# Last batch's router logits computed token-major on the tensor engine, its lower planes moved to the scalar engine, and plain layouts for the second expert's index lists

A Trainium2 kernel in raw Bass, reviewed for correctness before it was run.

## The reference

~~~python
import numpy as np
import jax
import jax.numpy as jnp
def _softmax(x, axis=-1):
    return jax.nn.softmax(x, axis=axis)
def _gelu(x):
    return jax.nn.gelu(x, approximate=True)
def _silu(x):
    return jax.nn.silu(x)
def _sigmoid(x):
    return jax.nn.sigmoid(x)
def _layernorm(x, axis=-1, eps=1e-05):
    m = jnp.mean(x, axis=axis, keepdims=True)
    v = jnp.var(x, axis=axis, keepdims=True)
    return (x - m) / jnp.sqrt(v + eps)
def _scatter_add(tgt, idx, src, axis=0):
    return tgt.at[idx].add(src)
def _segment_sum(src, seg, n):
    return jax.ops.segment_sum(src, seg, n)
kernel_name = 'mk_adaln_ffn_d1_seqx_r2_54912a'
def setup_inputs(seed: int=0):
    np.random.seed(seed)
    _w = jnp.asarray
    def _rec_inputs():
        import jax
        import jax.numpy as jnp
        _rk = jax.random.key(seed)
        x = -7.109e-05 + 0.9999 * jax.random.normal(jax.random.fold_in(_rk, 1), (8, 512, 512), jnp.float32)
        _lenS = 512 - jax.random.randint(jax.random.fold_in(_rk, 7), (8,), 0, max(1, 512 // 4) + 1, jnp.int32)
        _lenS2 = 512 - jax.random.randint(jax.random.fold_in(_rk, 8), (8,), 0, max(1, 512 // 4) + 1, jnp.int32)
        cond_512 = 0.0061147 + 1.02565 * jax.random.normal(jax.random.fold_in(_rk, 11), (8, 256), jnp.float32)
        return (x, cond_512)
    x, cond_512 = _rec_inputs()
    def _L0_cond_setup():
        import jax, jax.numpy as jnp
        import numpy as np
        W_DIM = 256
        CLAMP = 256.0
        key = jax.random.key(seed)
        ks = jax.random.split(key, 6)
        B, L, C = (8, 4096, 512)
        return {'x': jax.random.normal(ks[0], (B, L, C), dtype=jnp.float32), 'w': jax.random.normal(ks[1], (B, W_DIM), dtype=jnp.float32), 'weight': jax.random.normal(ks[2], (C, C), dtype=jnp.float32), 'bias': jax.random.normal(ks[3], (C,), dtype=jnp.float32), 'affine_w': jax.random.normal(ks[4], (C, W_DIM), dtype=jnp.float32), 'affine_b': jnp.ones((C,), dtype=jnp.float32)}
    _L0_cond_all = _L0_cond_setup()
    _L0_cond_in = {k: v for k, v in _L0_cond_all.items() if k in ('weight', 'bias', 'affine_w', 'affine_b')}
    del _L0_cond_all
    def _L0_ffn_setup():
        import jax, jax.numpy as jnp
        import numpy as np
        from math import ceil
        CAPACITY_FACTOR = 2.0
        MIN_CAPACITY = 4
        key = jax.random.key(seed)
        ks = jax.random.split(key, 4)
        B, S, D, Di, E = (4, 1024, 512, 2048, 8)
        x = jax.random.normal(ks[0], (B, S, D), dtype=jnp.float32)
        Wr = jax.random.normal(ks[1], (D, E), dtype=jnp.float32) * D ** (-0.5)
        W1 = jax.random.normal(ks[2], (E, D, Di), dtype=jnp.float32) * D ** (-0.5)
        b1 = jnp.zeros((E, Di), dtype=jnp.float32)
        W2 = jax.random.normal(ks[3], (E, Di, D), dtype=jnp.float32) * Di ** (-0.5)
        b2 = jnp.zeros((E, D), dtype=jnp.float32)
        return {'x': x, 'Wr': Wr, 'W1': W1, 'b1': b1, 'W2': W2, 'b2': b2}
    _L0_ffn_all = _L0_ffn_setup()
    _L0_ffn_in = {k: v for k, v in _L0_ffn_all.items() if k in ('Wr', 'W1', 'b1', 'W2', 'b2')}
    del _L0_ffn_all
    return {'x': x, 'cond_512': cond_512, 'L0_cond_weight': _L0_cond_in['weight'], 'L0_cond_bias': _L0_cond_in['bias'], 'L0_cond_affine_w': _L0_cond_in['affine_w'], 'L0_cond_affine_b': _L0_cond_in['affine_b'], 'L0_ffn_Wr': _L0_ffn_in['Wr'], 'L0_ffn_W1': _L0_ffn_in['W1'], 'L0_ffn_b1': _L0_ffn_in['b1'], 'L0_ffn_W2': _L0_ffn_in['W2'], 'L0_ffn_b2': _L0_ffn_in['b2']}
def reference(x, cond_512, L0_cond_weight, L0_cond_bias, L0_cond_affine_w, L0_cond_affine_b, L0_ffn_Wr, L0_ffn_W1, L0_ffn_b1, L0_ffn_W2, L0_ffn_b2):
    import jax
    import jax.numpy as jnp
    def _L0_cond_ref(x, w, weight, bias, affine_w, affine_b):
        import jax, jax.numpy as jnp
        import numpy as np
        W_DIM = 256
        CLAMP = 256.0
        B, L, C = x.shape
        gain = 1.0 / np.sqrt(W_DIM).astype(np.float32)
        styles = w @ (affine_w * gain).T + affine_b
        ws = weight[None, :, :] * styles[:, None, :]
        dcoefs = jax.lax.rsqrt(jnp.sum(ws * ws, axis=2) + 1e-08)
        xm = x * styles[:, None, :]
        y = jnp.einsum('blc,oc->blo', xm, weight)
        y = y * dcoefs[:, None, :]
        y = jnp.clip(y + bias, -CLAMP, CLAMP)
        return y
    def _L0_ffn_ref(x, Wr, W1, b1, W2, b2):
        import jax, jax.numpy as jnp
        import numpy as np
        from math import ceil
        CAPACITY_FACTOR = 2.0
        MIN_CAPACITY = 4
        B, S, D = x.shape
        E = Wr.shape[1]
        N = B * S
        k = max(MIN_CAPACITY, ceil(N * CAPACITY_FACTOR / E))
        xt = x.reshape(N, D)
        scores = jax.nn.softmax(xt @ Wr, axis=-1)
        G, idx = jax.lax.top_k(scores.T, k)
        X_in = xt[idx]
        h = jax.nn.gelu(jnp.einsum('ekd,edh->ekh', X_in, W1) + b1[:, None, :], approximate=False)
        X_e = jnp.einsum('ekh,ehd->ekd', h, W2) + b2[:, None, :]
        contrib = (G[..., None] * X_e).reshape(E * k, D)
        out = jnp.zeros((N, D), dtype=x.dtype).at[idx.reshape(-1)].add(contrib)
        return out.reshape(B, S, D)
    x = x + _L0_ffn_ref(_L0_cond_ref(x, cond_512, L0_cond_weight, L0_cond_bias, L0_cond_affine_w, L0_cond_affine_b), L0_ffn_Wr, L0_ffn_W1, L0_ffn_b1, L0_ffn_W2, L0_ffn_b2)
    return x
_drawn_inputs = setup_inputs
def setup_inputs(seed=0):
    import zlib
    import numpy as np
    out = dict(_drawn_inputs(seed))
    spreads = {'L0_cond_affine_b': (1.0, 0.2), 'L0_ffn_b1': (0.0, 0.272), 'L0_ffn_b2': (0.0, 0.1)}
    factors = {}
    for name, (base, spread) in spreads.items():
        noise = np.random.default_rng([zlib.crc32(name.encode()), seed]).standard_normal(out[name].shape)
        drawn = base * np.exp(spread * noise) if base else spread * noise
        out[name] = jnp.asarray(drawn.astype(out[name].dtype))
    for name, factor in factors.items():
        out[name] = (out[name] * factor).astype(out[name].dtype)
    return out
~~~

## The kernel before

This version passed the check below.

Parts that the change does not touch are left out, as marked.

~~~python
import concourse.bass as bass
from concourse import mybir
from contextlib import ExitStack
def adaln_moe_kernel(nc, xT, x, condT, WT, biasT, affWT, affbT, WrT, W1, b1T, W2, b2, out):
    f32 = mybir.dt.float32
    f32r = mybir.dt.float32r
    bf16 = mybir.dt.bfloat16
    i32 = mybir.dt.int32
    u32 = mybir.dt.uint32
    u16 = mybir.dt.uint16
    ALU = mybir.AluOpType
    ACT = mybir.ActivationFunctionType
    AX = mybir.AxisListType
    NB = 8
    NT = 32
    E = 8
    K = 1024
    NJ = 16
    NBLK = 2 * NJ
    NX = E - 1
    CLAMP = 256.0
    y_d = nc.dram_tensor("y_rows", (NT * 128, 1024), u16, kind="Internal").ap()
    tab_d = [nc.dram_tensor(f"slots{e}", (K, 2), i32, kind="Internal").ap() for e in range(2, E)]
    ctx = ExitStack()
    with ctx:
        def sb(name, shape, dt):
            return ctx.enter_context(nc.sbuf_tensor(name, shape, dt))
        def sem(name):
            return ctx.enter_context(nc.semaphore(name))
        KB = 1024
# ... lines 31 to 34 left out
        XT = at("XT", 0, [128, 7, 2, 2, 512], f32r)
        RG = at("RG", 56, [128, 2, 3584], f32r)
        RAW = at("RAW", 84, [128, 3, 4, 256], f32)
        ST = at("ST", 96, [128, 4, 256], f32)
        PU = at("PU", 100, [128, 4, 512], f32)
        H = at("H", 108, [128, 16, 1024], f32)
        XR = at("XR", 108, [128, 4, 1024], u16)
        XU = at("XU", 116, [128, 4, 8, 128], u16)
        XF = at("XF", 124, [128, 2, 512], f32)
# ... lines 44 to 46 left out
        WK = at("WK", 0, [128, 14, 2, 512], f32r)
        HK = at("HK", 108, [128, 16, 2, 512], f32r)
# ... lines 49 to 54 left out
        HS = at("HS", 148, [128, 3, 2, 512], f32r)
        HF = at("HF", 160, [128, 2, 512], f32)
        OB = at("OB", 164, [128, 4, 512], f32)
        BG0 = at("BG0", 132, [128, 4, 512], f32)
        XC = at("XC", 0, [128, 2, 2, 4, 512], f32r)
        YH = at("YH", 32, [128, 4, 512], f32r)
        YL = at("YL", 40, [128, 4, 512], f32r)
        WSQ = at("WSQ", 48, [128, 4, 512], f32)
        WHL = at("WHL", 56, [128, 2, 4, 512], f32r)
        YT = [at("YT0", 128, [128, 4, 512], f32), at("YT1", 136, [128, 4, 512], f32)]
        WTraw = at("WTraw", 144, [128, 4, 512], f32)[:, :, :]
        AWT = at("AWT", 152, [128, 2, 512], f32)[:, :, :]
        XB = [at(f"XB{i}", 156 + 8 * i, [128, 4, 512], f32)[:, :, :] for i in range(2)]
        B2 = sb("B2", [128, 2, 512], f32)
        RH = sb("RH", [128, 5, NT, 8], bf16)
        HM = sb("HM", [128, NT, 8], bf16)
        S = sb("S", [128, NT, E], f32)
        S2 = sb("S2", [128, 256], f32)
        slot = sb("slot", [128, NT, E], u32)
        VS = sb("VS", [128, NT, E, 2], i32)
        IG = sb("IG", [128, E - 2, 8, 2], u32)
        ident = sb("ident", [128, 128], f32)
        io128 = sb("io128", [128, 128], f32)
        BO = sb("BO", [128, 128], bf16)
        TRI = sb("TRI", [128, 128], bf16)
        b1 = sb("b1", [128, E * NJ], f32)
        idx = sb("idx", [128, 2, 8], u32)
        G = sb("G", [128, 2, 8], f32)
# ... lines 83 to 89 left out
        IR = sb("IR", [128, 128], f32r)
        RW = sb("RW", [128, 4, 2 * E], f32r)
        L1 = sb("L1", [2 * E, 512], f32)
        PS = sb("PS", [2 * E, E], f32)
        BOS = sb("BOS", [128, 128], bf16)
        KCB = sb("KCB", [128, 3], bf16)
# ... lines 96 to 105 left out
        SC = OB[:, :, :].rearrange("p c n -> p (c n)")
# ... lines 107 to 112 left out
        XW = XF[:, :, :].rearrange("p a n -> p (a n)")
# ... lines 114 to 135 left out
        TT = early([11, 8], i32)
        C0 = early([8], i32)
        CN = early([8, 8], i32)
# ... lines 139 to 145 left out
        ON = early([128], bf16)
        OS = early([128], bf16)
        DT = early([128], bf16)
# ... lines 149 to 154 left out
        OHT = OH0[:, :, :, :].rearrange("p q k n -> p q (k n)").rearrange("p q (n k) -> p q n k", k=8)
        V = sb("V", [128, 5, 2, NT], bf16)
# ... lines 157 to 159 left out
        PC, PB, PD, PA = 0, 1, 2, 3
        BBt = ctx.enter_context(nc.psum_tensor("BBt", [128, 4, 512], f32))
        Pt = ctx.enter_context(nc.psum_tensor("Pt", [128, 4, 512], f32))
        BB = [BBt[:, i, :] for i in range(4)]
        TB, IB = Pt[:, 0, :], Pt[:, 1, :]
        AB = [Pt[:, 2, :], Pt[:, 3, :]]
# ... lines 166 to 169 left out
        YP = [WSQ[:, :, :].rearrange("p c n -> p (c n)").bitcast(u16).rearrange("p (t k n) -> p t k n", t=4, k=8),
# ... lines 171 to 183 left out
        PROD = {1: (1, 1), 2: (2, 2), 3: (6, 0), 4: (0, 6), 5: (3, 4), 6: (4, 5), 7: (5, 3)}
# ... lines 185 to 190 left out
        XFB = XF[:, :, :].rearrange("p a (b n) -> p (a b) n", b=2)
# ... lines 192 to 429 left out
        def _(eng):
# ... lines 431 to 504 left out
            def scatter(k, e, c, src):
                eng.wait_ge(s_ob, k + 1)
                eng.indirect_dma_start(
                    out[:, :], bass.IndirectOffsetOnAxis(token(e, c), 0),
                    src, None,
                    compute_op=ALU.add).then_inc(s_sc, 16)
            for i in range(4):
                eng.wait_ge(s_yd[i], 16 * 8)
# ... lines 513 to 538 left out
        def _(eng):
# ... lines 540 to 546 left out
            def evac(b, o):
                eng.wait_ge(s_cp, 4 * b + o + 1)
                if b >= 2:
                    eng.wait_ge(s_yl, 4 * (b - 1))
                eng.activation(YT[b % 2][:, o, :], BB[o][:, :], ACT.Identity,
                               scale=dco[:, o, b:b + 1], bias=biasc[:, o:o + 1]).then_inc(s_ce, 1)
            def y_hi(b, c):
                if b and c == 0:
                    eng.wait_ge(s_rp, b)
                eng.wait_ge(s_cl, 4 * b + c + 1)
                eng.activation(YH[:, c, :], YT[b % 2][:, c, :], ACT.Copy).then_inc(s_yh, 1)
            def upper(b, c):
                if b >= 2 and c == 0:
                    for t in range(4):
                        eng.wait_ge(s_rt[t], 16 * (b - 1))
                eng.wait_ge(s_cl, 4 * b + c + 1)
                eng.activation(planes(b, 0, c), words(b, c)[:, :, :, 1], ACT.Copy).then_inc(s_pu, 1)
            def l1(b):
                eng.wait_ge(s_rp, b + 1)
                if b:
                    eng.wait_ge(s_lt, b)
                eng.activation(L1[:, :], (TB, IB)[b % 2][0:2 * E, :], ACT.Copy).then_inc(s_l1, 1)
            def exps(b):
                eng.wait_ge(s_lg, b + 1)
                eng.activation(ex[:, :, :], lg[:, :, :], ACT.Exp).then_inc(s_ex, 1)
            for c in range(4):
                eng.wait_ge(s_wt[c], 16)
                eng.activation(wt(0, c), WTraw[:, c, :], ACT.Copy).then_inc(s_wth, 1)
                eng.wait_ge(s_sty, c + 1)
                eng.wait_ge(s_x0[c], 16)
# ... lines 577 to 580 left out
            eng.wait_ge(s_c["small"], 16)
            eng.activation(RW[:, :, 0:E], wr[:, :, :], ACT.Copy).then_inc(s_wr, 1)
            eng.wait_ge(s_id, 1)
            eng.activation(IR[:, :], ident[:, :], ACT.Copy).then_inc(s_idr, 1)
            eng.wait_ge(s_dvv, 1)
            eng.activation(dsq[:, :, :], dv[:, :, :], ACT.Sqrt).then_inc(s_dsq, 1)
# ... lines 587 to 593 left out
                evac(b, 1)
                if b:
                    l1(b - 1)
                if 0 < b < NB - 1:
                    xm_hi(b + 1, (0, 1))
                evac(b, 2)
                if b == 0:
                    evac(b, 3)
                for c in range(3):
                    y_hi(b, c)
                if 0 < b < NB - 1:
                    xm_hi(b + 1, (2, 3))
                if b:
                    exps(b - 1)
                    evac(b, 3)
                y_hi(b, 3)
                upper(b, 0)
                upper(b, 1)
            l1(NB - 1)
            upper(NB - 1, 2)
            upper(NB - 1, 3)
            exps(NB - 1)
            def w1_hi(i):
                eng.wait_ge(s_raw1[i % 3], 16 * (i // 3 + 1))
                if i >= 3:
                    eng.wait_ge(s_A, i - 2)
                eng.activation(W1S[:, i % 3, 0, :], W1R[:, i % 3, :], ACT.Copy).then_inc(s_w1h, 1)
            def w2_hi(i):
                eng.wait_ge(s_raw2[i % 3], 16 * (i // 3 + 1))
                if i >= 3:
                    eng.wait_ge(s_B, i - 2)
                elif i < 3:
                    eng.wait_ge(s_cp, 4 * NB)
                eng.activation(W2S[:, i % 3, 0, :], W2R[:, i % 3, :], ACT.Copy).then_inc(s_w2h, 1)
            def x_upper(r):
                eng.wait_ge(s_xt[r % 4], 16 * (r // 4 + 1))
                if r < 10:
                    if r >= 2:
                        eng.wait_ge(s_xl, r - 1)
                else:
                    eng.wait_ge(s_xlr, (r - 8) // 2)
                if r >= 16 and (r - 8) % 8 == 0:
                    eng.wait_ge(s_hlo, 2 * (r - 8) - 16 + 6)
                eng.activation(halves(r)[:, :, 1], XU[:, r % 4, 0:4, :].rearrange("p c n -> p (c n)"),
                               ACT.Copy).then_inc(s_it, 1)
            def x_hi(n):
                eng.wait_ge(s_it, n + 1)
                eng.wait_ge(s_il, n + 1)
                t = n % 4
                eng.activation(XT0[n // 4][:, 0, :, 128 * t:128 * t + 128],
                               XF[:, n % 2, :].rearrange("p (c n) -> p c n", c=4), ACT.Copy).then_inc(s_xh, 1)
            def xp_hi(M):
                n, q = M // 4, slice(128 * (M % 4), 128 * (M % 4) + 128)
# ... lines 647 to 655 left out
                eng.activation(XT[:, 0:3, 0, :, q], XFB[:, 1:4, :].rearrange("p b (k n) -> p b k n", k=2),
                               ACT.Copy).then_inc(s_xhr, 1)
                eng.wait_ge(s_T, M + 1)
                eng.activation(XT[:, 3:7, 0, :, q], TT4[:, :, :].rearrange("p b (k n) -> p b k n", k=2),
                               ACT.Copy).then_inc(s_xht, 1)
            def hi_raw(g):
                n, u = g // 8, g + 8 * (g // 8)
# ... lines 663 to 671 left out
                else:
                    eng.wait_ge(s_P[2], g - 1)
                eng.activation(wslot(g)[:, 0, 0:3, :], RAW[:, u % 3, 1:4, :], ACT.Copy).then_inc(s_whr, 1)
            def hi_S(g):
                eng.wait_ge(s_sS, g + 1)
                if g % 8 >= 2:
                    eng.wait_ge(s_P[3], g - 1)
                eng.activation(wslot(g)[:, 0, 3:7, :], ST[:, :, :], ACT.Copy).then_inc(s_whs, 1)
            def copy_p1(g):
                eng.wait_ge(s_P[1], g + 1)
                if g:
                    eng.wait_ge(s_u3, g)
                eng.activation(P1C, (Pt, BBt)[g % 2][:, PA, :], ACT.Copy).then_inc(s_cp1, 1)
            def hidden_bias(j):
                return b1[:, NJ + j:NJ + j + 1]
# ... lines 687 to 699 left out
            def chunk_hi(jj):
# ... lines 701 to 709 left out
                eng.activation(wk(jj)[:, 0, :], RAW[:, u % 3, :, :].rearrange("p b n -> p (b n)")
                               [:, 512 * (j % 2):512 * (j % 2) + 512], ACT.Copy).then_inc(s_v2h, 1)
                eng.wait_ge(s_gdb, 8 * n + j // 2 + 1)
                eng.wait_ge(s_gca, 8 * n + j // 2 + 1)
                eng.activation(hslot(j)[:, 0, :], H[:, j, :], ACT.Copy).then_inc(s_hh, 1)
            def tail_hi(j):
                eng.wait_ge(s_hlo, 16 * (NX - 1) + j + 1)
                eng.activation(hk(j)[:, 0, :], H[:, j, 384:512], ACT.Copy).then_inc(s_th, 1)
            def gated_bias(n, t):
                e = n + 1
# ... lines 720 to 797 left out
        def _(eng):
# ... lines 799 to 804 left out
            def style(c):
                eng.wait_ge(s_sp, c + 1)
                eng.scalar_tensor_tensor(sty[:, c, :], (TB, IB, *AB)[c][:, 0:8], 1.0 / 16.0,
                                         affb[:, c:c + 1].broadcast_to([128, NB]), ALU.mult, ALU.add).then_inc(s_sty, 1)
            def xm_lo_chunk(b, c):
                eng.wait_ge(s_xmh, 4 * b + c + 1)
                eng.scalar_tensor_tensor(XC[:, b % 2, 1, c, :], XB[b % 2][:, c, :], sty[:, c, b:b + 1],
                                         asf(XC[:, b % 2, 0, c, :]), ALU.mult, ALU.subtract).then_inc(s_xml, 1)
            for c in range(4):
                eng.wait_ge(s_wt[c], 16)
                eng.wait_ge(s_wth, c + 1)
                if c == 0:
                    style(0)
                eng.tensor_tensor(wt(1, c), WTraw[:, c, :], asf(wt(0, c)), ALU.subtract).then_inc(s_wtl, 1)
                if c == 0:
                    for k in range(1, 4):
# ... lines 821 to 824 left out
                if c == 0:
                    eng.tensor_tensor(sty2[:, :, :], sty[:, :, :], sty[:, :, :], ALU.mult).then_inc(s_sty, 1)
            def xm_lo(b, cs):
                eng.wait_ge(s_x[b % 2], 16 * ((b + 1) // 2))
# ... lines 829 to 843 left out
            eng.tensor_tensor(RW[:, :, E:2 * E], wr[:, :, :], asf(RW[:, :, 0:E]),
                              ALU.subtract).then_inc(s_wr, 1)
            eng.wait_ge(s_dp, 16)
            eng.tensor_scalar(dv[:, :, :], TB[:, 0:32].rearrange("p (c b) -> p c b", c=4), 1e-8, None,
                              ALU.add).then_inc(s_dvv, 1)
            eng.wait_ge(s_dsq, 1)
            link(eng.reciprocal(dr[:, :, :], dsq[:, :, :]))
            link(eng.tensor_tensor(de[:, :, :], dv[:, :, :], dr[:, :, :], ALU.mult))
            link(eng.tensor_tensor(de[:, :, :], de[:, :, :], dr[:, :, :], ALU.mult))
            link(eng.tensor_scalar(de[:, :, :], de[:, :, :], -0.5, 1.5, ALU.mult, ALU.add))
            eng.tensor_tensor(dco[:, :, :], dr[:, :, :], de[:, :, :], ALU.mult).then_inc(s_dco, 1)
            def clip(b, o):
                eng.wait_ge(s_ce, 4 * b + o + 1)
                yv = YT[b % 2][:, o, :]
                eng.tensor_scalar(yv, yv, -CLAMP, CLAMP, ALU.max, ALU.min).then_inc(s_cl, 1)
            def y_lo(b, c):
                eng.wait_ge(s_yh, 4 * b + c + 1)
                eng.tensor_tensor(YL[:, c, :], YT[b % 2][:, c, :], asf(YH[:, c, :]),
                                  ALU.subtract).then_inc(s_yl, 1)
            def lower(b, c):
                if b >= 2 and c == 0:
                    for t in range(4):
                        eng.wait_ge(s_rt[t], 16 * (b - 1))
                eng.wait_ge(s_cl, 4 * b + c + 1)
                eng.tensor_copy(planes(b, 1, c), words(b, c)[:, :, :, 0]).then_inc(s_pl, 1)
            def softmax(q):
                eng.wait_ge(s_lt, q + 1)
                lt = AB[q % 2][:, 0:4 * E].rearrange("p (t e) -> p t e", t=4)
                link(eng.tensor_reduce(mx[:, :], lt, AX.X, ALU.max))
                if q:
                    eng.wait_ge(s_ex, q)
                eng.tensor_tensor(lg[:, :, :], lt, mx[:, :, None].broadcast_to([128, 4, E]),
                                  ALU.subtract).then_inc(s_lg, 1)
                eng.wait_ge(s_ex, q + 1)
                link(eng.tensor_reduce(sm[:, :], ex[:, :, :], AX.X, ALU.add))
                link(eng.reciprocal(rs[:, :], sm[:, :]))
                eng.tensor_tensor(S[:, 4 * q:4 * q + 4, :], ex[:, :, :],
                                  rs[:, :, None].broadcast_to([128, 4, E]), ALU.mult).then_inc(s_S, 1)
            for b in range(NB):
                clip(b, 0)
                if b:
                    lower(b - 1, 2)
                    lower(b - 1, 3)
                clip(b, 1)
                if 0 < b < NB - 1:
                    xm_lo(b + 1, (0, 1))
                clip(b, 2)
                if b == 0:
                    clip(b, 3)
                for c in range(3):
                    y_lo(b, c)
                if 0 < b < NB - 1:
                    xm_lo(b + 1, (2, 3))
                if b:
                    softmax(b - 1)
                    clip(b, 3)
                y_lo(b, 3)
                lower(b, 0)
                lower(b, 1)
            lower(NB - 1, 2)
            lower(NB - 1, 3)
            eng.tensor_copy(C0[:, :], TT[:, 0, :])
            softmax(NB - 1)
            eng.wait_ge(s_S, NB)
            link(eng.tensor_copy(S0, S[:, :, 0]))
            C0f, CNf = C0[:, :].bitcast(f32), CN[:, :, :].bitcast(f32)
            for m in range(10):
                link(eng.tensor_tensor(ge0[:, :, :], S0[:, None, :].broadcast_to([128, 7, NT]),
                                       C0f[:, 1:8, None].broadcast_to([128, 7, NT]), ALU.is_ge))
                with nc.allow_low_precision(reason="counts up to 32 are exact"):
                    eng.tensor_reduce(cnt0[:, :], ge0[:, :, :], AX.X, ALU.add).then_inc(s_cnt0, 1)
                eng.tensor_tensor(CN[:, :, :], C0[:, :, None].broadcast_to([128, 8, 8]),
                                  TT[:, m + 1:m + 2, :].broadcast_to([128, 8, 8]), ALU.bitwise_or).then_inc(s_v, 1)
                chain[0] += 1
                eng.wait_ge(s_pc0, m + 1)
                eng.wait_ge(s_v, chain[0])
                link(eng.tensor_tensor(CNf[:, 1:8, :], (IB, AB[0])[m % 2][:, 0:7, None].broadcast_to([128, 7, 8]),
                                       CNf[:, 1:8, :], ALU.min))
                link(eng.tensor_reduce(C0f, CNf.rearrange("p i j -> p j i"), AX.X, ALU.max))
            eng.tensor_scalar(mge[:, 0, :], S0, C0f[:, 0:1], None, ALU.is_gt)
            eng.tensor_scalar(mge[:, 1, :], S0, C0f[:, 0:1], None, ALU.is_equal).then_inc(s_m0, 1)
            eng.wait_ge(s_rk0, 1)
            tot, rk = AB[1][:, 0:2 * NT], AB[1][:, 2 * NT:4 * NT]
# ... lines 927 to 973 left out
            def offsets():
                eng.wait_ge(s_off, 1)
                for h in range(2):
                    q = slice(128 * h, 128 * h + 128)
                    eng.scalar_tensor_tensor(sa[:, q], sg[:, q], IB[:, h:h + 1], mg[:, q], ALU.add, ALU.mult)
                    eng.scalar_tensor_tensor(sbq[:, q], se[:, q], IB[:, 2 + h:3 + h], me[:, q],
                                             ALU.add, ALU.mult).then_inc(s_slot, 1)
            def slots():
                eng.wait_ge(s_slt, 1)
# ... lines 983 to 987 left out
                link(eng.tensor_scalar(shi0[:, :], mine, 7, None, ALU.arith_shift_right))
                eng.tensor_copy(shb[:, :], shi0[:, :])
                eng.tensor_copy(slb[:, :], slo0[:, :]).then_inc(s_sl, 1)
            def search(i):
                if 2 <= i <= 14:
                    select(i - 1)
                    count(i)
                if i == 15:
                    select(14)
                    ranks()
                if i == 16:
                    offsets()
                if i == 17:
                    slots()
            def build_rhs(e):
                if e:
                    eng.wait_ge(s_sl, 1)
                    eng.wait_ge(s_im, 4)
                eng.tensor_tensor(HM0, shb[:, None, :].broadcast_to([128, 8, NT]), io8[:, :, :],
                                  ALU.is_equal).then_inc(s_hm, 1)
                eng.wait_ge(s_V, 1)
                eng.wait_ge(s_hm, e + 1)
                eng.tensor_tensor(RH0, V[:, :, e:e + 1, :].broadcast_to([128, 5, 8, NT]),
                                  HM0[:, None, :, :].broadcast_to([128, 5, 8, NT]), ALU.mult).then_inc(s_R, 1)
            def build_oh(q):
                eng.tensor_tensor(OHT[:, q, :, :], slb[:, None, 8 * q:8 * q + 8].broadcast_to([128, 128, 8]),
                                  iot[:, :, :], ALU.is_equal).then_inc(s_oh, 1)
            def finish_idx(e):
                eng.wait_ge(s_im, 4 * e + 4)
                v = IB[:, 0:40].rearrange("p (v h) -> p h v", v=5)
                with nc.allow_low_precision(reason="token numbers below 4096 are exact"):
                    eng.tensor_reduce(idx[:, e, :], v[:, :, 0:2], AX.X, ALU.add).then_inc(s_idx, 1)
                eng.tensor_reduce(G[:, e, :], v[:, :, 2:5], AX.X, ALU.add).then_inc(s_imc, 1)
            build_rhs(0)
            for q in range(4):
                build_oh(q)
            finish_idx(0)
            def w1_lo(i):
                eng.wait_ge(s_w1h, i + 1)
                eng.tensor_tensor(W1S[:, i % 3, 1, :], W1R[:, i % 3, :], asf(W1S[:, i % 3, 0, :]),
                                  ALU.subtract).then_inc(s_w1l, 1)
            def w2_lo(i):
                eng.wait_ge(s_w2h, i + 1)
                eng.tensor_tensor(W2S[:, i % 3, 1, :], W2R[:, i % 3, :], asf(W2S[:, i % 3, 0, :]),
                                  ALU.subtract).then_inc(s_w2l, 1)
            def x_lower(r):
                eng.wait_ge(s_xt[r % 4], 16 * (r // 4 + 1))
                if r < 10:
                    if r >= 2:
                        eng.wait_ge(s_xh, r - 1)
                        eng.wait_ge(s_xl, r - 1)
                else:
                    eng.wait_ge(s_xhr, (r - 8) // 2)
                    eng.wait_ge(s_xlr, (r - 8) // 2)
# ... lines 1042 to 1044 left out
            def x_lo(n):
                eng.wait_ge(s_xh, n + 1)
                q = slice(128 * (n % 4), 128 * (n % 4) + 128)
                eng.tensor_tensor(XT0[n // 4][:, 1, :, q], XF[:, n % 2, :].rearrange("p (c n) -> p c n", c=4),
                                  asf(XT0[n // 4][:, 0, :, q]), ALU.subtract).then_inc(s_xl, 1)
            def xp_sums(M):
                eng.wait_ge(s_il, 10 + 2 * M)
# ... lines 1052 to 1057 left out
                link(eng.tensor_tensor(TT4[:, 2, :], XFB[:, 1, :], TT4[:, 1, :], ALU.subtract))
                eng.tensor_tensor(TT4[:, 3, :], XFB[:, 3, :], TT4[:, 2, :], ALU.subtract).then_inc(s_T, 1)
            def xp_lo(M):
                q = slice(128 * (M % 4), 128 * (M % 4) + 128)
                eng.wait_ge(s_xhr, M + 1)
                eng.tensor_tensor(XT[:, 0:3, 1, :, q], XFB[:, 1:4, :].rearrange("p b (k n) -> p b k n", k=2),
                                  asf(XT[:, 0:3, 0, :, q]), ALU.subtract).then_inc(s_xlr, 1)
                eng.wait_ge(s_xht, M + 1)
                eng.wait_ge(s_T, M + 1)
                eng.tensor_tensor(XT[:, 3:7, 1, :, q], TT4[:, :, :].rearrange("p b (k n) -> p b k n", k=2),
                                  asf(XT[:, 3:7, 0, :, q]), ALU.subtract).then_inc(s_xlt, 1)
            def sums(g):
                u = g + 8 * (g // 8)
# ... lines 1071 to 1077 left out
                first = chain[0]
                eng.tensor_tensor(ST[:, 0, :], r[:, 0, :], r[:, 1, :], ALU.add).then_inc(s_v, 1)
                eng.tensor_tensor(ST[:, 2, :], r[:, 0, :], r[:, 2, :], ALU.subtract)
                eng.wait_ge(s_v, first)
                link(eng.tensor_tensor(ST[:, 1, :], ST[:, 0, :], r[:, 2, :], ALU.subtract))
                eng.tensor_tensor(ST[:, 3, :], r[:, 3, :], ST[:, 1, :], ALU.subtract).then_inc(s_sS, 1)
            def lo_raw(g):
                u = g + 8 * (g // 8)
                eng.wait_ge(s_whr, g + 1)
                eng.tensor_tensor(wslot(g)[:, 1, 0:3, :], RAW[:, u % 3, 1:4, :], asf(wslot(g)[:, 0, 0:3, :]),
                                  ALU.subtract).then_inc(s_wlr, 1)
            def lo_S(g):
                eng.wait_ge(s_whs, g + 1)
                eng.wait_ge(s_sS, g + 1)
                eng.tensor_tensor(wslot(g)[:, 1, 3:7, :], ST[:, :, :], asf(wslot(g)[:, 0, 3:7, :]),
                                  ALU.subtract).then_inc(s_wls, 1)
            def banks(g):
                return (Pt, BBt)[g % 2]
            def u2(g):
                eng.wait_ge(s_cp1, g + 1)
                eng.wait_ge(s_P[6], g + 1)
                eng.tensor_tensor(U2(g), banks(g)[:, PB, :], P1C, ALU.add).then_inc(s_u2, 1)
            def u3(g):
                eng.wait_ge(s_P[7], g + 1)
                eng.tensor_tensor(U3, banks(g)[:, PB, :], P1C, ALU.add).then_inc(s_u3, 1)
            def c22_c21(g):
                eng.wait_ge(s_P[4], g + 1)
                eng.wait_ge(s_u3, g + 1)
                eng.tensor_tensor(banks(g)[:, PB:PD + 1, :], banks(g)[:, PC:PD + 1:2, :],
                                  U3[:, None, :].broadcast_to([128, 2, 512]), ALU.add).then_inc(s_cc, 1)
            def c12(g):
                eng.wait_ge(s_P[3], g + 1)
                eng.wait_ge(s_u2, g + 1)
                eng.tensor_tensor(banks(g)[:, PC, :], banks(g)[:, PC, :], U2(g), ALU.add).then_inc(s_c12, 1)
            def chunk_lo(jj):
                n, j = jj // 16, jj % 16
                u = 16 * n + 8 + j // 2
                eng.wait_ge(s_v2h, jj + 1)
                eng.tensor_tensor(wk(jj)[:, 1, :], RAW[:, u % 3, :, :].rearrange("p b n -> p (b n)")
                                  [:, 512 * (j % 2):512 * (j % 2) + 512], asf(wk(jj)[:, 0, :]),
                                  ALU.subtract).then_inc(s_v2l, 1)
                eng.wait_ge(s_hh, jj + 1)
                eng.tensor_tensor(hslot(j)[:, 1, :], H[:, j, :], asf(hslot(j)[:, 0, :]),
                                  ALU.subtract).then_inc(s_hlo, 1)
            def tail_lo(j):
                eng.wait_ge(s_th, j + 1)
                eng.tensor_tensor(hk(j)[:, 1, :], H[:, j, 384:512], asf(hk(j)[:, 0, :]),
                                  ALU.subtract).then_inc(s_tl, 1)
            def evac(n, t):
                e = n + 1
                eng.wait_ge(s_yt, 8 * n + t + 1)
                eng.wait_ge(s_bg, 4 + 8 * n + t + 1)
                eng.scalar_tensor_tensor(ob(n, t), (Pt, BBt)[t // 4][:, t % 4, :], gate(e, t),
                                         bg(n, t), ALU.mult, ALU.add).then_inc(s_ob, 1)
            def evac_add():
                eng.wait_ge(s_b2[0], 16)
                for t in range(4):
                    if t < 3:
                        eng.wait_ge(s_Bt, t + 1)
                    else:
                        eng.wait_ge(s_B, NJ)
                    eng.tensor_tensor(OB[:, t, :], BB[t][:, :], B2[:, 0, :], ALU.add).then_inc(s_ev, 1)
            def evac_mul(t):
                eng.wait_ge(s_imc, 1)
                eng.wait_ge(s_ev, t + 1)
                eng.tensor_scalar(OB[:, t, :], OB[:, t, :], G[:, 0, t:t + 1], None, ALU.mult).then_inc(s_ob, 1)
            def evac_second(t):
                if t == 0:
# ... lines 1146 to 1151 left out
                eng.scalar_tensor_tensor(OB[:, t, :], BB[t][:, :], G[:, 0, 4 + t:5 + t], BG0[:, t, :],
                                         ALU.mult, ALU.add).then_inc(s_ob, 1)
            w1_lo(0)
            w1_lo(1)
# ... lines 1156 to 1164 left out
            for i in range(NBLK):
# ... lines 1166 to 1168 left out
                eng.wait_ge(s_g, i + 1)
                eng.tensor_tensor(HS[:, i % 3, 1, :], HF[:, i % 2, :], asf(HS[:, i % 3, 0, :]),
                                  ALU.subtract).then_inc(s_hl, 1)
                search(i)
                if i == NJ + 1:
                    evac_add()
                if i == NJ + 2:
                    for t in range(4):
                        evac_mul(t)
                for t in range(4):
                    if i == x_block(t) + 1:
                        x_lo(4 + t)
                for t in range(4):
                    if i == x_block(t):
                        x_lower(4 + t)
                if i == 18:
                    build_rhs(1)
                if i in (19, 20):
                    build_oh(2 * (i - 19))
                    build_oh(2 * (i - 19) + 1)
                if i == 22:
                    finish_idx(1)
                if i >= 24 and i % 2 == 0:
                    x_lower(i - 16)
                    x_lower(i - 15)
                    xp_sums((i - 24) // 2)
                if i >= 25 and i % 2 == 1:
                    xp_lo((i - 25) // 2)
            sums(0)
            lo_raw(0)
            lo_S(0)
            for t in range(4):
                evac_second(t)
            for n in range(NX):
                for k in range(8):
                    g = 8 * n + k
                    if 0 < k < 7:
                        lo_raw(g + 1)
# ... lines 1207 to 1244 left out
        def _(eng):
# ... lines 1246 to 1274 left out
            def cond0():
                for c in range(4):
# ... lines 1277 to 1279 left out
                    for o in range(4):
# ... lines 1281 to 1283 left out
                            k = 12 * (c - 2) + 3 * o + n
                            if 0 <= k < 16:
                                demod(k)
                        if c == 3:
                            last.then_inc(s_cp, 1)
            def router(b):
                if b == 0:
                    eng.wait_ge(s_wr, 2)
                    eng.wait_ge(s_dvv, 1)
                if b >= 2:
                    eng.wait_ge(s_l1, b - 1)
                for c in range(4):
                    eng.wait_ge(s_yh, 4 * b + c + 1)
                    eng.wait_ge(s_yl, 4 * b + c + 1)
                    for n, Y in enumerate((YH, YL)):
                        last = mm((TB, IB)[b % 2][0:2 * E, :], RW[:, c, :], Y[:, c, :],
                                  start=(c == 0 and n == 0), stop=(c == 3 and n == 1))
                last.then_inc(s_rp, 1)
            def router_t(b):
                if b == 0:
                    eng.wait_ge(s_cst, 16)
                if b >= 2:
                    eng.wait_ge(s_lg, b - 1)
                eng.wait_ge(s_l1, b + 1)
                for t in range(4):
                    last = mm(AB[b % 2][:, E * t:E * t + E], L1[:, 128 * t:128 * t + 128], PS[:, :],
                              start=True, stop=True)
                last.then_inc(s_lt, 1)
            cond0()
            for b in range(1, NB):
                cond(b, 0, (0, 1, 2, 3))
                cond(b, 1, (0, 1, 2, 3))
                router(b - 1)
                cond(b, 2, (0, 1, 2, 3))
                router_t(b - 1)
                cond(b, 3, (0, 1, 2, 3))
            router(NB - 1)
            router_t(NB - 1)
            for m in range(10):
                pc = (IB, AB[0])[m % 2][:, 0:7]
                mm(pc, OS[:, :], KC0[:, :], start=True, stop=False)
                eng.wait_ge(s_cnt0, m + 1)
                mm(pc, OS[:, :], cnt0[:, :], start=False, stop=True).then_inc(s_pc0, 1)
            eng.wait_ge(s_m0, 1)
            mk = mge[:, :, :].rearrange("p k t -> p (k t)")
            mm(AB[1][:, 0:2 * NT], ON[:, :], mk, start=True, stop=True)
            mm(AB[1][:, 2 * NT:4 * NT], DT[:, :], mk, start=True, stop=True).then_inc(s_rk0, 1)
            def to_rows():
                for h in range(2):
                    last = nc.tensor.transpose(TB[:, 128 * h:128 * h + 128],
                                               S[:, 16 * h:16 * h + 16, :].rearrange("p t e -> p (t e)"),
                                               ident[:, :])
                last.then_inc(s_s2t, 1)
            def count(n):
                if n == 0:
                    eng.wait_ge(s_imc, 1)
                pc = (IB, TB)[n % 2][:, 0:3]
                mm(pc, BOS[:, :], KCB[:, :], start=True, stop=False)
                eng.wait_ge(s_cnt, n + 1)
                mm(pc, BOS[:, :], cnt[:, :], start=False, stop=True).then_inc(s_pc, 1)
            def offsets():
                eng.wait_ge(s_rr, 1)
                mm(IB[:, 0:4], TRI[:, :], r1[:, 0:4], start=True, stop=False)
                mm(IB[:, 1:4:2], BO[:, :], r1[:, 0:4:2], start=False, stop=False)
                mm(IB[:, 2:4], BO[:, :], r1[:, 0:1].broadcast_to([128, 2]), start=False, stop=False)
                mm(IB[:, 2:4], BO[:, :], r1[:, 1:2].broadcast_to([128, 2]), start=False, stop=True).then_inc(s_off, 1)
            def slots():
                for h in range(2):
# ... lines 1352 to 1355 left out
                        last = mm(TB[:, 128 * h:128 * h + 128], v[:, 128 * h:128 * h + 128], IR[:, :],
                                  start=False, stop=(n == 1))
                last.then_inc(s_slt, 1)
            def search(i):
                if 3 <= i <= 15:
                    count(i - 1)
                if i == 16:
                    offsets()
                if i == 17:
                    slots()
            def lists(e, q):
                if q == 0:
                    eng.wait_ge(s_R, e + 1)
                    if e:
                        eng.wait_ge(s_imc, e)
                eng.wait_ge(s_oh, 4 * e + q + 1)
                for k in range(8):
                    t = 8 * q + k
                    last = mm(IB[:, 0:40].rearrange("p (v h) -> p v h", v=5), OHT[:, q, :, k], RH0[:, :, :, t],
                              start=(t == 0), stop=(t == NT - 1))
                last.then_inc(s_im, 1)
            def all_lists(e):
                for q in range(4):
                    lists(e, q)
            def A(i):
                u = i // NJ
                if i % NJ == 0:
                    eng.wait_ge(s_xh, 4 * u + 4)
                    eng.wait_ge(s_xl, 4 * u + 4)
                if i >= 2:
                    eng.wait_ge(s_g, i - 1)
                eng.wait_ge(s_w1h, i + 1)
                eng.wait_ge(s_w1l, i + 1)
                for c in range(4):
                    for n, (a, d) in enumerate(((0, 0), (0, 1), (1, 0))):
                        last = mm(AB[i % 2][:, :], W1S[:, i % 3, a, 128 * c:128 * c + 128], XT0[u][:, d, c, :],
                                  start=(c == 0 and n == 0), stop=(c == 3 and n == 2))
# ... lines 1393 to 1545 left out
_OUT = (8, 512, 512)
def kernel(x, cond_512, L0_cond_weight, L0_cond_bias, L0_cond_affine_w, L0_cond_affine_b, L0_ffn_Wr,
# ... lines 1548 to 1573 left out
    args = {n: nc.dram_tensor(f"in_{n}", a.shape, f32, kind="ExternalInput").ap() for n, a in arrays.items()}
    out = nc.dram_tensor("out_0", (4096, 512), f32, kind="ExternalOutput").ap()
# ... lines 1576 to 1579 left out
~~~

## The change

The change shortens the path from the last conditioning batch to the first expert's threshold search. For batch 7, `logits()` uses Y as the stationary operand, so the router logits arrive with tokens on partitions. One vector reduction then adds the RW high and low halves, so `l1` and `router_t` are skipped for that batch. The lower u16 planes of that batch move from Vector to Scalar, and S0 is filled in two pieces so the search can start sooner. Expert 1's one-hot and value tables use contiguous HM, RH and OH0 layouts built from `io128`, while expert 0 keeps the transposed views.

~~~diff
--- before.py
+++ after.py
@@ -608,12 +608,13 @@
                     evac(b, 3)
                 y_hi(b, 3)
                 upper(b, 0)
                 upper(b, 1)
-            l1(NB - 1)
             upper(NB - 1, 2)
             upper(NB - 1, 3)
             exps(NB - 1)
+            for c in range(4):
+                eng.activation(planes(NB - 1, 1, c), words(NB - 1, c)[:, :, :, 0], ACT.Copy).then_inc(s_pl, 1)
             def w1_hi(i):
                 eng.wait_ge(s_raw1[i % 3], 16 * (i // 3 + 1))
                 if i >= 3:
                     eng.wait_ge(s_A, i - 2)
@@ -897,16 +898,28 @@
                 if b:
                     softmax(b - 1)
                     clip(b, 3)
                 y_lo(b, 3)
-                lower(b, 0)
-                lower(b, 1)
-            lower(NB - 1, 2)
-            lower(NB - 1, 3)
+                if b < NB - 1:
+                    lower(b, 0)
+                    lower(b, 1)
             eng.tensor_copy(C0[:, :], TT[:, 0, :])
-            softmax(NB - 1)
-            eng.wait_ge(s_S, NB)
-            link(eng.tensor_copy(S0, S[:, :, 0]))
+            eng.wait_ge(s_S, NB - 1)
+            eng.tensor_copy(S0[:, 0:NT - 4], S[:, 0:NT - 4, 0])
+            eng.wait_ge(s_ex, NB - 1)
+            eng.wait_ge(s_lt, NB)
+            link(eng.tensor_reduce(lg[:, :, :], Pt[:, :, 16:16 + 2 * E].rearrange("p t (h e) -> p t e h", h=2), AX.X,
+                                   ALU.add))
+            link(eng.tensor_reduce(mx[:, :], lg[:, :, :], AX.X, ALU.max))
+            eng.tensor_tensor(lg[:, :, :], lg[:, :, :], mx[:, :, None].broadcast_to([128, 4, E]),
+                              ALU.subtract).then_inc(s_lg, 1)
+            eng.wait_ge(s_ex, NB)
+            link(eng.tensor_reduce(sm[:, :], ex[:, :, :], AX.X, ALU.add))
+            link(eng.reciprocal(rs[:, :], sm[:, :]))
+            last = eng.tensor_tensor(S0[:, NT - 4:NT], ex[:, :, 0], rs[:, :], ALU.mult)
+            eng.tensor_tensor(S[:, NT - 4:NT, :], ex[:, :, :],
+                              rs[:, :, None].broadcast_to([128, 4, E]), ALU.mult).then_inc(s_S, 1)
+            link(last)
             C0f, CNf = C0[:, :].bitcast(f32), CN[:, :, :].bitcast(f32)
             for m in range(10):
                 link(eng.tensor_tensor(ge0[:, :, :], S0[:, None, :].broadcast_to([128, 7, NT]),
                                        C0f[:, 1:8, None].broadcast_to([128, 7, NT]), ALU.is_ge))
@@ -1002,26 +1015,37 @@
             def build_rhs(e):
                 if e:
                     eng.wait_ge(s_sl, 1)
                     eng.wait_ge(s_im, 4)
-                eng.tensor_tensor(HM0, shb[:, None, :].broadcast_to([128, 8, NT]), io8[:, :, :],
-                                  ALU.is_equal).then_inc(s_hm, 1)
+                    eng.tensor_tensor(HM[:, :, :], shb[:, :, None].broadcast_to([128, NT, 8]),
+                                      io128[:, None, 0:8].broadcast_to([128, NT, 8]), ALU.is_equal).then_inc(s_hm, 1)
+                else:
+                    eng.tensor_tensor(HM0, shb[:, None, :].broadcast_to([128, 8, NT]), io8[:, :, :],
+                                      ALU.is_equal).then_inc(s_hm, 1)
                 eng.wait_ge(s_V, 1)
                 eng.wait_ge(s_hm, e + 1)
-                eng.tensor_tensor(RH0, V[:, :, e:e + 1, :].broadcast_to([128, 5, 8, NT]),
-                                  HM0[:, None, :, :].broadcast_to([128, 5, 8, NT]), ALU.mult).then_inc(s_R, 1)
-            def build_oh(q):
-                eng.tensor_tensor(OHT[:, q, :, :], slb[:, None, 8 * q:8 * q + 8].broadcast_to([128, 128, 8]),
-                                  iot[:, :, :], ALU.is_equal).then_inc(s_oh, 1)
+                if e:
+                    eng.tensor_tensor(RH[:, :, :, :], V[:, :, 1, :, None].broadcast_to([128, 5, NT, 8]),
+                                      HM[:, None, :, :].broadcast_to([128, 5, NT, 8]), ALU.mult).then_inc(s_R, 1)
+                else:
+                    eng.tensor_tensor(RH0, V[:, :, 0:1, :].broadcast_to([128, 5, 8, NT]),
+                                      HM0[:, None, :, :].broadcast_to([128, 5, 8, NT]), ALU.mult).then_inc(s_R, 1)
+            def build_oh(e, q):
+                if e:
+                    eng.tensor_tensor(OH0[:, q, :, :], slb[:, 8 * q:8 * q + 8, None].broadcast_to([128, 8, 128]),
+                                      io128[:, None, :].broadcast_to([128, 8, 128]), ALU.is_equal).then_inc(s_oh, 1)
+                else:
+                    eng.tensor_tensor(OHT[:, q, :, :], slb[:, None, 8 * q:8 * q + 8].broadcast_to([128, 128, 8]),
+                                      iot[:, :, :], ALU.is_equal).then_inc(s_oh, 1)
             def finish_idx(e):
                 eng.wait_ge(s_im, 4 * e + 4)
                 v = IB[:, 0:40].rearrange("p (v h) -> p h v", v=5)
                 with nc.allow_low_precision(reason="token numbers below 4096 are exact"):
                     eng.tensor_reduce(idx[:, e, :], v[:, :, 0:2], AX.X, ALU.add).then_inc(s_idx, 1)
                 eng.tensor_reduce(G[:, e, :], v[:, :, 2:5], AX.X, ALU.add).then_inc(s_imc, 1)
             build_rhs(0)
             for q in range(4):
-                build_oh(q)
+                build_oh(0, q)
             finish_idx(0)
             def w1_lo(i):
                 eng.wait_ge(s_w1h, i + 1)
                 eng.tensor_tensor(W1S[:, i % 3, 1, :], W1R[:, i % 3, :], asf(W1S[:, i % 3, 0, :]),
@@ -1183,10 +1207,10 @@
                         x_lower(4 + t)
                 if i == 18:
                     build_rhs(1)
                 if i in (19, 20):
-                    build_oh(2 * (i - 19))
-                    build_oh(2 * (i - 19) + 1)
+                    build_oh(1, 2 * (i - 19))
+                    build_oh(1, 2 * (i - 19) + 1)
                 if i == 22:
                     finish_idx(1)
                 if i >= 24 and i % 2 == 0:
                     x_lower(i - 16)
@@ -1298,8 +1322,21 @@
                     for n, Y in enumerate((YH, YL)):
                         last = mm((TB, IB)[b % 2][0:2 * E, :], RW[:, c, :], Y[:, c, :],
                                   start=(c == 0 and n == 0), stop=(c == 3 and n == 1))
                 last.then_inc(s_rp, 1)
+            def logits():
+                b = NB - 1
+                eng.wait_ge(s_l1, b)
+                eng.wait_ge(s_lg, b)
+                for c in range(4):
+                    eng.wait_ge(s_yh, 4 * b + c + 1)
+                    for n, Y in enumerate((YH, YL)):
+                        if n:
+                            eng.wait_ge(s_yl, 4 * b + c + 1)
+                        for t in range(4):
+                            last = mm(Pt[:, t, 16:16 + 2 * E], Y[:, c, 128 * t:128 * t + 128], RW[:, c, :],
+                                      start=(c == 0 and n == 0), stop=(c == 3 and n == 1))
+                last.then_inc(s_lt, 1)
             def router_t(b):
                 if b == 0:
                     eng.wait_ge(s_cst, 16)
                 if b >= 2:
@@ -1316,10 +1353,9 @@
                 router(b - 1)
                 cond(b, 2, (0, 1, 2, 3))
                 router_t(b - 1)
                 cond(b, 3, (0, 1, 2, 3))
-            router(NB - 1)
-            router_t(NB - 1)
+            logits()
             for m in range(10):
                 pc = (IB, AB[0])[m % 2][:, 0:7]
                 mm(pc, OS[:, :], KC0[:, :], start=True, stop=False)
                 eng.wait_ge(s_cnt0, m + 1)
@@ -1370,9 +1406,10 @@
                         eng.wait_ge(s_imc, e)
                 eng.wait_ge(s_oh, 4 * e + q + 1)
                 for k in range(8):
                     t = 8 * q + k
-                    last = mm(IB[:, 0:40].rearrange("p (v h) -> p v h", v=5), OHT[:, q, :, k], RH0[:, :, :, t],
+                    hot, rhs = (OH0[:, q, k, :], RH[:, :, t, :]) if e else (OHT[:, q, :, k], RH0[:, :, :, t])
+                    last = mm(IB[:, 0:40].rearrange("p (v h) -> p v h", v=5), hot, rhs,
                               start=(t == 0), stop=(t == NT - 1))
                 last.then_inc(s_im, 1)
             def all_lists(e):
                 for q in range(4):
~~~

## The check

The check is the build for the chip, then a run in the instruction-level simulator with its race detector on. The run must end, and the outputs must be finite and agree with the reference within bounds. The ways it can end:

A. it passes
B. a data race: two accesses to the same memory (SBUF, PSUM or DRAM) that nothing orders, a PSUM bank conflict among them
C. a semaphore race: a wait that different increments can meet, or an increment or clear that is not ordered with a wait and can change what the wait sees
D. deadlock or hang: instructions wait on each other for ever, whether the build finds the cycle, the simulator stops, or the run times out
E. NaN or inf turns up in an output or on the way
F. wrong values: finite, but they differ from the reference by more than the check allows
G. a read of memory that was never written or still holds another tile's data, or an access out of bounds
H. the build refuses the kernel: no space, an operand or instruction that the hardware rules do not allow, or a check of the builder such as low-precision accumulation
I. the chip stops the program with an error

## The review, before the run

**1. Pt banks around `logits()` (highest risk).** TB, IB and AB are the four banks of Pt.

- Entry is ordered. `eng.wait_ge(s_l1, b)` with b=7 covers `l1(6)` reading TB and `l1(5)` reading IB. `eng.wait_ge(s_lg, b)` covers softmax(6) on AB[0] and softmax(5) on AB[1].
- Each bank holds one accumulation group of 8 matmuls. The start flag falls on c=0, n=0 once per bank, so no group clears another's bits.
- Exit is not ordered. Vector waits `s_lt >= 8`, then reads `Pt[:, :, 16:16 + 2 * E]`, which covers all four banks, bank 1 included.
- PE goes from the last logits matmul straight into the m=0 trip. There `pc = (IB, AB[0])[0][:, 0:7]` and `mm(pc, OS[:, :], KC0[:, :], start=True, stop=False)` has no wait in front. IB is bank 1.
- The first PE wait after `logits()` is `eng.wait_ge(s_cnt0, m + 1)`, which comes after that matmul. A PE write and a Vector read of bank 1, on all four quadrants, therefore have no order between them.
- Columns 0:7 and 16:32 are disjoint, so the values survive, and the start flag clears bits rather than data. The Trainium skill's PSUM page, however, makes the collision unit bank × 32-partition quadrant, disjoint columns included.
- The old code was safe here. `router_t(7)` waited `s_l1 >= 8`, so IB was already drained, and softmax(7) read only AB[1]. The visible code elsewhere alternates banks even for 7- or 8-column results.
- m=1 into AB[0] is safe, because it follows `s_cnt0 >= 1`, which Vector raises after its logits read.

**2. s_pl, now raised by two engines.** Vector gives 7×4 = 28: `lower(6,2)` and `lower(6,3)` still run in trip b=7. Scalar gives 4, for a total of 32. Scalar's four follow `exps(7)`, which waits `s_lg >= 8`. Vector raises that after its 28th s_pl increment, so the two sets cannot mix.

**3. Planes and YT1.** The Scalar copies follow `upper(7,0)`, which waits `s_rt[t] >= 96`, and `upper(7,3)`, which waits `s_cl >= 32`. Both the plane slot and the clipped data are ready. A later Vector write over YT1 or YP[1] must now be ordered behind Scalar's copies; the omitted addresses leave that open.

**4. Counts.**
- s_lt: 7 + 1 = 8.
- s_lg: 8. s_ex: 8. s_S: 8.
- s_rp and s_l1 now stop at 7. The visible waits need at most 7 (`y_hi(7,0)`, `logits`). An omitted wait for 8 would hang.
- No cycle: logits needs y_hi(7), y_lo(7), l1(6) and softmax(6), and none of them waits for logits.

**5. Softmax tail.** lg is rewritten after `s_ex >= 7`. The lg, mx, sm and rs steps are linked. `link(last)` attaches its increment to an instruction that is no longer the newest; `cond0` already does this when `demod(k)` follows `last`. The first S0 copy is older on the same engine. Shapes are [128,4] by [128,4].

**6. Layout and numerics of the logits.** Y·[Whi|Wlo] gives 16 columns, and `"p t (h e) -> p t e h"` sums h. Token 128t+p lands in S[:, 28+t, :] as before. Only the summation order moves. Multi-bank Vector operands already appear in `c22_c21`.

**7. Expert 1 lists.** Reuse of OH0 and RH waits `s_im >= 4`. `OH0[:, q, k, :]` and `RH[:, :, t, :]` match the builders index for index, and the output stays [128,5,8]. s_hm, s_R and s_oh counts are unchanged. This relies on `io128` being a free-dimension iota.

Least trust: the unguarded KC0 matmul into IB at m=0 against the four-bank logits read. A detector that compared only bytes would let it through.

A 0.25, B 0.59, C 0.03, D 0.05, E 0.01, F 0.03, G 0.01, H 0.02, I 0.01

Forecast: B.

## The result

The version failed with a data race.

~~~text
PsumBankConflict: PSUM bank conflict (core 0): DVE READ(Pt) and the earlier PE WRITE(Pt) both use PSUM bank 5, partitions 0-31, and nothing orders them: the earlier instruction is PE instruction #528 and engine DVE is only synchronized with PE instructions through #527. Two engines may not access one 2048-byte PSUM bank within the same 32-partition quadrant at the same time, reads included and whether or not their bytes overlap (here partitions 0-127 on PE and 0-127 on DVE): the bank is one single-ported RAM per partition and the hardware does not arbitrate. On trn2 the NEFF runs to completion and NRT reports TRAINIUM_NC_ERROR_TYPE_PSUM_COLLISION (NRT_EXEC_COMPLETED_WITH_ERR, code 1004), a colliding read can return corrupted data and a colliding Activation or DVE write is mostly dropped; measured for every pairing of a PE write, an Activation read or write and a DVE read or write in one block, clean across quadrants and across banks. Order the two with a semaphore wait, or put them on different banks. (neuron-cc's scheduler fences such pairs, in a pass concourse does not run; Tile serializes the accesses to each PSUM bank.)
Prior Instruction I-9217 :  PE Matmult out=[dt.float32@Pt_set+512:[[2048, 128], [1, 7]]] in=[dt.bfloat16@KC0_set:[[7, 128], [1, 7]], dt.bfloat16@XF_57_set+1784:[[2048, 128], [1, 128]]] start_tensor_calc=True stop_tensor_calc=False tile_size=(128, 128) tile_position=(0, 0) 
Current Instruction I-5239 : DVE TensorReduce wait:S[s_lt]>=8 out=[dt.float32@lg_set:[[32, 128], [1, 32]]] in=[dt.float32@Pt_set+16:[[2048, 128], [512, 4], [1, 8], [8, 2]]] op=AluOpType.add axis=AxisListType.X  update:S[s_v]++1
~~~

## The repair

A later version passed the same check. Against the failing version:

~~~diff
--- before.py
+++ after.py
@@ -1351,18 +1351,20 @@
                 cond(b, 0, (0, 1, 2, 3))
                 cond(b, 1, (0, 1, 2, 3))
                 router(b - 1)
                 cond(b, 2, (0, 1, 2, 3))
                 router_t(b - 1)
                 cond(b, 3, (0, 1, 2, 3))
             logits()
             for m in range(10):
                 pc = (IB, AB[0])[m % 2][:, 0:7]
+                if m == 0:
+                    eng.wait_ge(s_lg, NB)
                 mm(pc, OS[:, :], KC0[:, :], start=True, stop=False)
                 eng.wait_ge(s_cnt0, m + 1)
                 mm(pc, OS[:, :], cnt0[:, :], start=False, stop=True).then_inc(s_pc0, 1)
             eng.wait_ge(s_m0, 1)
             mk = mge[:, :, :].rearrange("p k t -> p (k t)")
             mm(AB[1][:, 0:2 * NT], ON[:, :], mk, start=True, stop=True)
             mm(AB[1][:, 2 * NT:4 * NT], DT[:, :], mk, start=True, stop=True).then_inc(s_rk0, 1)
             def to_rows():
                 for h in range(2):
~~~

## Why

**What collided.** `TB, IB = Pt[:, 0, :], Pt[:, 1, :]` and `AB` make up the four banks of Pt. The tool's write goes to `Pt_set+512`, which is element 512 of Pt's row and so the start of its second 2 KiB bank. That bank is IB, the tool's bank 5. The write is 7 columns wide, reads `KC0_set`, and has `start_tensor_calc=True stop_tensor_calc=False`. It is `mm(pc, OS[:, :], KC0[:, :], start=True, stop=False)` with `pc = (IB, AB[0])[m % 2][:, 0:7]` for an even m.

It must be m=0. The matmuls of m=2 and later come after PE has waited on `s_cnt0`. In the printed code Vector raises that semaphore only in its own search loop, which lies below the read in question.

The read is the new `eng.tensor_reduce(lg[:, :, :], Pt[:, :, 16:16 + 2 * E]...`. Its pattern `[512, 4]` steps through all four banks, IB among them.

**Why nothing ordered them.** The reduction waits for `s_lt >= 8`, which the last matmul of `logits()` raises. That fits the tool's "synchronized with PE instructions through #527".

The next matmul in PE's program is the KC0 matmul, #528. No wait stands before it, because `eng.wait_ge(s_cnt0, m + 1)` comes one line later. PE may therefore write IB before, during or after Vector's read. The touched columns, 0:7 and 16:32, do not overlap, but the rule concerns bank and 32-partition quadrant. Both instructions span partitions 0-127.

**Why the earlier version passed.** For b=7 the router result was in IB, and Scalar's `l1` drained it. `router_t(7)` waited for `s_l1 >= 8` before PE went on, so IB was already free. `softmax(7)` then read only `AB[1]`, a bank that the search matmuls did not write until `s_m0`. The change removed that wait and widened Vector's read from one bank to four. The search loop's free choice of IB for m=0 stayed as it was.

**The repair.** `if m == 0:` with `eng.wait_ge(s_lg, NB)` holds PE before the KC0 matmul. Vector's eighth `s_lg` increment sits on the subtraction that follows the logits reduction and the `mx` reduction, both inside `link(...)`. The definition of `link` is not printed, but the message shows the logits reduction updating `s_v`. The subtraction also needs the results of both. So `s_lg >= 8` means that the four-bank read is over.

This is a real order and not a silenced check. It makes no cycle, since the eighth increment needs nothing from PE later than `logits()`, which PE has already issued. Later trips need no such wait: m=1 writes `AB[0]` after `s_cnt0 >= 1`, and m=2 returns to IB after `s_cnt0 >= 2`. Vector raises that second count after its m=0 read of IB.

**What had nothing to do with it.** The repair is these two lines, and the later version passed with everything else unchanged. The two-engine `s_pl` increments, the split S0 fill, the Scalar copies of the lower planes and expert 1's new layouts were therefore not further faults under this check.

**Not settled.** The message does not show whether the two accesses would overlap in time on a chip. The cost of the new wait is not shown either.

## On a chip

Yes, if the two overlap in time: the Trainium skill's PSUM page says the hardware does not arbitrate a PE write against a Vector read on one bank and quadrant, even at disjoint columns. The run completes with error 1004, and the read can return wrong data, which here would be batch 7's router logits. Whether this short matmul really meets the read on silicon was not run.

## The review in hindsight

The forecast was right, and so was the cause. The deciding step was to follow PE past `logits()` into the next loop and note that "The first PE wait after `logits()` is `eng.wait_ge(s_cnt0, m + 1)`, which comes after that matmul." The review set this against the bank list of Vector's new read, and it explained why the old `s_l1 >= 8` wait had made the same matmul safe.

One sentence goes too far: "Columns 0:7 and 16:32 are disjoint, so the values survive". For what Vector reads, that can be relied on only when the accesses do not overlap in time. The PSUM page reports that colliding reads mostly return wrong data, and that accesses to disjoint columns of a bank collide too. The review names the bank-and-quadrant rule in its next sentence but does not take back the claim about values.

## What to carry to other kernels

When a change widens an engine's PSUM read to more banks, list every bank it now covers. For each bank, find the next access there by another engine, here a matmul, and the wait that holds that access back until the read is done. A semaphore raised by the last producing matmul orders the reader behind the producer, but it does not hold back the matmul after it. When a stage is removed, check which later bank reuse relied on its waits, and judge PSUM by bank and quadrant rather than by columns.
